# A change to a kernel

A Trainium2 kernel in raw Bass. Each change is traced through the code before it is run; then its result is given, and at the end why.

## The inputs

From the reference program:

~~~python
kernel_name = 'mk_adaln_ffn_d2_seqx_r8_0a114b'
~~~

The reference program's inputs, by name, type and shape:

~~~text
x: float32 [32, 32, 256]
cond_2048: float32 [32, 256]
L0_cond_b: float32 [256]
L0_ffn_attn_norm_w: float32 [256]
L0_ffn_q_w: float32 [2048, 256]
L0_ffn_k_w: float32 [512, 256]
L0_ffn_v_w: float32 [512, 256]
L0_ffn_o_w: float32 [256, 2048]
L0_ffn_q_norm_w: float32 [128]
L0_ffn_k_norm_w: float32 [128]
L0_ffn_ffn_norm_w: float32 [256]
L0_ffn_gate_w: float32 [8, 256]
L0_ffn_wg: float32 [8, 176, 256]
L0_ffn_wu: float32 [8, 176, 256]
L0_ffn_wd: float32 [8, 256, 176]
L1_cond_ada_w: float32 [256, 1536]
L1_cond_ada_b: float32 [1536]
L1_cond_qkv_w: float32 [256, 6144]
L1_cond_qkv_b: float32 [6144]
L1_cond_out_w: float32 [2048, 256]
L1_cond_out_b: float32 [256]
L1_cond_ffn_w1: float32 [256, 1024]
L1_cond_ffn_b1: float32 [1024]
L1_cond_ffn_w2: float32 [1024, 256]
L1_cond_ffn_b2: float32 [256]
L1_ffn_A: float32 [8, 64, 256]
L1_ffn_B: float32 [8, 256, 64]
L1_ffn_Wr: float32 [8, 256]
L1_ffn_br: float32 [8]
~~~

## The kernel

This version passes the check below. Parts that the changes do not touch are left out, as marked.

~~~python
from contextlib import ExitStack
import numpy as np
import concourse.bass as bass
from concourse import mybir
ALU = mybir.AluOpType
ACT = mybir.ActivationFunctionType
F32 = mybir.dt.float32
U32 = mybir.dt.uint32
F32R = mybir.dt.float32r
AX_X = mybir.AxisListType.X
P = 128
D = 256
DH = 128
DK = D // P
BATCH, SEQ = 32, 32
TOK = BATCH * SEQ
TILES = TOK // P
BT = P // SEQ
HQ, HKV = 16, 4
REP = HQ // HKV
BANK = 512
CHUNKS = TOK // BANK
CB = BANK // SEQ
CT = BANK // P
# ... lines 25 to 28 left out
MI = EI // P
GROUPS = HQ // 4
MLP = 4 * D
MM = MLP // P
RANK = 64
ER = NE * RANK
MR = ER // P
NADA = 6 * DK
# ... lines 37 to 41 left out
SS = 3
# ... lines 43 to 55 left out
def build_program(nc, x_tok, x_T, cond_T, cols, consts, rope_w, w_qkv0, w_o0, w_gate0, w_moe, w_ada,
                  w_attn1, w_ffn1, w_lora, w_r, out):
    with ExitStack() as ctx:
        def sb(name, shape, dt=F32):
            return ctx.enter_context(nc.sbuf_tensor(name, shape, dt))
        def sem(name):
            return ctx.enter_context(nc.semaphore(name))
# ... lines 63 to 68 left out
        ada = sb("ada", [P, NADA, BATCH])
        xT = sb("xT", [P, DK, TOK])
        yT = sb("yT", [P, DK, TOK])
# ... lines 72 to 78 left out
        strm_hi = sb("strm_hi", [P, SS, 4, P], F32R)
        strm_lo = sb("strm_lo", [P, SS, 4, P], F32R)
        raw_s = sb("raw_s", [P, SS * STREAM])
        work = sb("work", [P, 9728])
        bd = sb("bd", [P, 2, 16, BT, SEQ])
        pT = sb("pT", [P, HQ, SEQ])
        sm_s = sb("sm_s", [P, 16, SEQ])
        sm_e = sb("sm_e", [P, 16, SEQ])
# ... lines 87 to 100 left out
        ps = ctx.enter_context(nc.psum_tensor("ps", [P, 8, BANK], F32))
        comb_dram = nc.dram_tensor("comb_dram", [2, NE, TOK], F32, kind="Internal").ap()
        def c_(name, k=0, n=1):
            return col[:, COLS[name][0] + k:COLS[name][0] + k + n]
# ... lines 105 to 115 left out
        def carve(sizes):
            at, found = 0, []
# ... lines 118 to 124 left out
        PAIR = 2
# ... lines 126 to 143 left out
        qT1, kT1 = carve([4 * BANK, 4 * BANK])
        v1_ = work[:, 8 * BANK:16 * BANK]
        v1 = v1_.rearrange("p (r t n) -> p r t n", r=2, t=CT)
# ... lines 147 to 162 left out
        def flat(ap):
            return ap.rearrange("p a b -> p (a b)")
        def f32(ap):
            return ap.bitcast(F32)
        def batches(ap, n):
            return ap.rearrange("p (b l) -> p b l", b=n)
        def over(ap, n):
            return ap.unsqueeze(len(ap.shape)).broadcast_to([*ap.shape, n])
# ... lines 171 to 190 left out
        s_out1 = sem("out1")
# ... lines 192 to 202 left out
        s_piece_hi = sem("piece_hi")
        s_slice_hi = sem("slice_hi")
        s_squares = sem("squares")
        s_yrstd = sem("yrstd")
        s_s0_taken = sem("s0_taken")
# ... lines 208 to 214 stand in the diff
        s_ln2st = sem("ln2st")
        s_l2rstd = sem("l2rstd")
        s_xturn = sem("xturn")
        s_toep = sem("toep")
        s_y_act = sem("y_act")
# ... lines 220 to 242 left out
        s_xT1_copied = sem("xT1_copied")
        s_s1 = sem("s1")
        s_q1_copied = sem("q1_copied")
        s_pv1 = sem("pv1")
        s_pv1_hi = sem("pv1_hi")
        s_s1_shifted = sem("s1_shifted")
# ... lines 249 to 269 left out
        s_ada_ready = sem("ada_ready")
# ... lines 271 to 277 left out
        s_x1_ready = sem("x1_ready")
        s_z_ready = sem("z_ready")
        s_xn1_ready = sem("xn1_ready")
        s_pv1_lo = sem("pv1_lo")
# ... lines 282 to 286 left out
        s_bd1 = sem("bd1")
# ... lines 288 to 294 left out
        QK = NPROJ - 1
        ORDER = (QK - 1, *range(QK - 1), QK)
        QK_BANK = (2, 3, 0, 1, 2)
        Y_FIRST, Y_REST = slice(0, 2), slice(2, TILES)
        U = GROUPS * CHUNKS
# ... lines 300 to 303 left out
        HD = DH // 2
# ... lines 305 to 311 left out
        def parts_of(n, f):
# ... lines 313 to 315 left out
            return strm_hi[:, f % SS], strm_lo[:, f % SS]
        def conv_out(q, b, tiles):
            c, s = divmod(q, PAIR)
            rows = slice(SEQ * b, SEQ * (b + 1))
            src = ps[SEQ * q:SEQ * (q + 1), 4:8, :].rearrange("p e (i t b) -> p e i t b", i=SEQ // 2, b=BT)
            dst = hid[rows].rearrange("p t (e s i c) -> p s c e i t", e=4, s=PAIR, c=2)
            return dst[:, s, c, :, :, tiles], src[:, :, :, tiles, b]
# ... lines 323 to 328 stand in the diff
            return (s_out1, 4 * (u + 1)) if s == 3 else (s_proj1, 12 * u + 4 * (s + 1))
        @block.sync
        def _(sp):
            sp.dma_start(col[:], cols).then_inc(ld_cols, 16)
            sp.dma_start(cst[:], consts).then_inc(ld_consts, 16)
            sp.dma_start(xT[:], x_T).then_inc(ld_x, 16)
# ... lines 335 to 353 left out
            def spread(dst, layer, m, width, done_sem, s=slice(0, TOK)):
                lo, at = m * P, 0
                parts = []
                while at < P:
                    e = (lo + at) // width
                    n = min(P - at, (e + 1) * width - lo - at)
                    parts.append((e, at, n))
                    at += n
                if len(parts) == 1:
                    e, at, n = parts[0]
                    parts = [(e, 0, n // 2), (e, n // 2, n - n // 2)]
                for e, at, n in parts:
                    sp.dma_start(dst[at:at + n, :], comb_dram[layer, e:e + 1, s].broadcast_to([n, s.stop - s.start])).then_inc(done_sem, 16)
# ... lines 367 to 388 left out
            for f in range(SS, MM + MR - 1):
                sp.wait_ge(s_slice_lo, MI + f - SS + 1)
                src = w_ffn1[f] if f < MM else w_lora[f - MM]
                sp.dma_start(raw_t[:, f % SS, 0:2 * D], src).then_inc(ld_slice[f % SS], 16)
# ... lines 393 to 405 left out
        def _(pool):
            G = nc.gpsimd
            done = [0]
            def link(ins):
                done[0] += 1
                ins.then_inc(s_pool_chain, 1)
                pool.wait_ge(s_pool_chain, done[0])
            def inv_root(dst, src, n, scale, eps, done_sem):
                link(G.tensor_scalar(dst, src, scale, eps, ALU.mult, ALU.add))
                G.tensor_tensor(dst, dst, half[:, 0:n], ALU.pow).then_inc(done_sem, 1)
            def piece_lo(i, raw, slot):
                pool.wait_ge(s_piece_hi, i + 1)
                G.tensor_tensor(flat(w_lo[:, slot]), raw, flat(f32(w_hi[:, slot])),
                                ALU.subtract).then_inc(s_piece_lo, 1)
            def slice_lo(n, f, parts, last=True):
                pool.wait_ge(s_slice_hi, n + 1)
                hi, lo = parts_of(n, f)
                ins = G.tensor_tensor(flat(lo[:, 0:parts, :]), raw_t[:, f % SS, 0:parts * P],
                                      flat(f32(hi[:, 0:parts, :])), ALU.subtract)
                if last:
                    ins.then_inc(s_slice_lo, 1)
            link(G.memset(half[:], -0.5))
            pool.wait_ge(s_toep, BT)
            for i in range(NPROJ):
                piece_lo(i, raw0(i), i)
            def stats0(t):
# ... lines 432 to 435 left out
                for a, n in ((0, HKV), (HKV, HQ)):
# ... lines 437 to 440 left out
                    dst = nrt[:, t % 2, a:a + n]
                    link(G.tensor_scalar(dst, ssq[:, t % 2, a:a + n], r, r, ALU.mult, ALU.mult))
                    link(G.tensor_scalar(dst, dst, 1.0 / DH, 1e-6, ALU.mult, ALU.add))
                    link(G.tensor_tensor(dst, dst, half[:, 0:n], ALU.pow))
                    G.tensor_scalar(nrm[:, t % 2, a:a + n], dst, r, 1.0 if a == 0 else DH ** -0.5,
# ... lines 446 to 454 stand in the diff
            def moe_slice_lo(f):
                slice_lo(f, f, 4, last=False)
                G.tensor_tensor(down_lo[:, f % SS, :], raw_t[:, f % SS, 2 * D:3 * D], f32(down_hi[:, f % SS, :]),
                                ALU.subtract).then_inc(s_slice_lo, 1)
            for f in range(SS):
# ... lines 460 to 464 left out
            def mod_lo(n, t, src, done_sem):
                pool.wait_ge(s_mod_hi, n + 1)
                G.tensor_tensor(act_lo[:, :, t * P:(t + 1) * P], src.rearrange("p (m n) -> p m n", m=DK),
                                f32(act_hi[:, :, t * P:(t + 1) * P]), ALU.subtract).then_inc(done_sem, 1)
            for c in range(CHUNKS):
                for t in range(c * CT, (c + 1) * CT + 2):
# ... lines 471 to 473 left out
                    if t >= c * CT + 2:
                        mod_lo(t - 2, t - 2, mt[:, t % 2, :], s_xn1_ready)
# ... lines 476 to 493 left out
            G.tensor_tensor(flat(strm_lo[:, MM % SS, 2:4, :]), raw_t[:, 0, 2 * D:3 * D],
                            flat(f32(strm_hi[:, MM % SS, 2:4, :])), ALU.subtract).then_inc(s_slice_lo, 1)
# ... lines 496 to 498 left out
        def _(act):
            A = nc.scalar.activation
            squares = [0]
            def square(src, n, total):
                if squares[0] >= 3:
                    act.wait_ge(s_squares, squares[0] - 2)
                A(junk[:, squares[0] % 3, 0:n], src, ACT.Square, accum_out=total).then_inc(s_squares, 1)
                squares[0] += 1
            def piece_hi(i, raw_slot, slot):
                act.wait_ge(ld_piece[raw_slot], 16 * ((i - NPROJ) // RAWS + 2))
                A(flat(w_hi[:, slot]), raw_p[:, raw_slot, :], ACT.Copy).then_inc(s_piece_hi, 1)
            def slice_hi(n, f, parts, last=True):
                uses = f // SS + 1 if n < MI else (MI - 1 - f % SS) // SS + 1 + f // SS + 1
                act.wait_ge(ld_slice[f % SS], 16 * uses)
                ins = A(flat(parts_of(n, f)[0][:, 0:parts, :]), raw_t[:, f % SS, 0:parts * P], ACT.Copy)
                if last:
                    ins.then_inc(s_slice_hi, 1)
            def moe_slice_hi(f):
                slice_hi(f, f, 4, last=False)
                A(down_hi[:, f % SS, :], raw_t[:, f % SS, 2 * D:3 * D], ACT.Copy).then_inc(s_slice_hi, 1)
# ... lines 519 to 522 left out
            act.dma_start(shifts[SEQ * (BT - 1):P, 0:run - SEQ], flat_w(BT - 1, run - SEQ)).then_inc(ld_shifts, 16)
            edge_w = bass.AP(tensor=cols.tensor, offset=cols.offset + (P - 1) * NCOLS + COLS["convw"][0] + SEQ,
                             ap=[[1, SEQ], [1, SEQ]])
            act.dma_start(shifts[SEQ * (BT - 1):P, run - SEQ:run], edge_w).then_inc(ld_shifts, 16)
            def piece0_hi(i):
                act.wait_ge(ld_piece[i] if i < RAWS else ld_late[i - RAWS], 16)
                A(flat(w_hi[:, i]), raw0(i), ACT.Copy).then_inc(s_piece_hi, 1)
            def take_conv(tiles):
                for q in range(PAIR):
                    for b in range(BT):
                        A(*conv_out(q, b, tiles), ACT.Copy).then_inc(s_y_act, 1)
            def take_y(t):
                act.wait_ge(s_ytok_T, t + 1)
                for m in range(DK):
                    A(act_hi[:, m, t * P:(t + 1) * P], ps[:, Y_BANK, m * P:(m + 1) * P], ACT.Copy,
                      scale=c_("anw", m)).then_inc(s_yhi, 1)
            def square_y(t):
                square(hid[:, t, :], D, stat[:, t:t + 1])
            def exp0(t):
                act.wait_ge(s_s0_shifted, t + 1)
                A(sm_e[:], sm_s[:], ACT.Exp).then_inc(s_e0, 1)
            def take_proj(t, k):
                n = NPROJ * t + k
                act.wait_ge(s_proj0, n + 1)
                src = ps[:, k % 4, :]
                if k == NPROJ - 1:
# ... lines 549 to 551 left out
                    A(v0[:, t % 2, :], src, ACT.Copy, scale=stat[:, 8 + t:9 + t]).then_inc(s_v0_ready, 1)
# ... lines 553 to 557 left out
                A(raw[:, k, :], src, ACT.Copy).then_inc(s_raw_ready, 1)
                if k == 0 and t >= 1:
                    exp0(t - 1)
                at = 4 * k
                for h in range(4):
                    square(src[:, h * DH:(h + 1) * DH], DH, ssq[:, t % 2, at + h:at + h + 1])
            def take_qkT(t):
                if t >= 1:
                    act.wait_ge(s_s0, t)
                for k in range(QK):
                    f = QK * t + k
                    act.wait_ge(s_qkT_in_psum, f + 1)
                    A(qkT[:, k * BANK:(k + 1) * BANK], ps[:, QK_BANK[k], :], ACT.Copy).then_inc(s_qkT_copied, 1)
# ... lines 571 to 574 left out
            def take_pv0(t):
                if t >= 1:
                    act.wait_ge(s_o0_head, HQ * t)
                for b in range(BT):
                    act.wait_ge(s_pv0, BT * t + b + 1)
# ... lines 580 to 611 left out
            A(rt[:, 2], rt[:, 1], ACT.Exp).then_inc(s_gexp, 1)
            moe_slice_hi(1)
            moe_slice_hi(2)
            def hidden_hi(n):
# ... lines 616 to 618 left out
                A(hid_hi[:, n % 2, :], hm[:, n % 3, :], ACT.Copy).then_inc(s_hm_hi, 1)
            def gate(n):
# ... lines 621 to 623 left out
                A(sg[:, n % 2, :], ps[:, 4 + 2 * (n % 2), :], ACT.Silu).then_inc(s_sg_ready, 1)
# ... lines 625 to 627 left out
            for c in range(CHUNKS):
                A(cmbT[0:NE, c * BANK:(c + 1) * BANK], ps[0:NE, 2 + c, :], ACT.Copy).then_inc(s_combT_ready, 1)
# ... lines 630 to 642 left out
            def take_x1(t):
                act.wait_ge(s_zT, t + 1)
                src = ps[:, 6 + t % 2, 0:D].rearrange("p (m n) -> p m n", m=DK)
                A(xT[:, :, t * P:(t + 1) * P], src, ACT.Copy).then_inc(s_xT1_copied, 1)
            def mod_hi(n, t, src):
                act.wait_ge(s_mod, n + 1)
                A(act_hi[:, :, t * P:(t + 1) * P], src.rearrange("p (m n) -> p m n", m=DK),
                  ACT.Copy).then_inc(s_mod_hi, 1)
            def take_proj1(u):
                j = u // CHUNKS
                for k in range(12):
# ... lines 654 to 660 left out
                    src = ps[:, n % 2, :]
                    if k < 8:
                        if k == 0 and u >= 1:
                            act.wait_ge(s_s1, u)
                        dst, b = (qT1, "bq") if k < 4 else (kT1, "bk")
                        h = k % 4
                        A(dst[:, h * BANK:(h + 1) * BANK], src, ACT.Identity,
# ... lines 668 to 685 stand in the diff
            for t in range(CT + 1):
                if t < CT:
                    take_x1(t)
                if t >= 1:
                    mod_hi(t - 1, t - 1, mt[:, (t - 1) % 2, :])
            for u in range(U + 1):
                if u < U:
# ... lines 693 to 695 left out
                if u < U:
                    act.wait_ge(s_s1_shifted, u + 1)
                    A(sm_e[:], sm_s[:], ACT.Exp, scale=DH ** -0.5).then_inc(s_e1, 1)
# ... lines 699 to 701 left out
                if u < U:
# ... lines 703 to 707 left out
                if u == U - 1:
                    act.wait_ge(s_proj1, 12 * (U - 2))
                    act.wait_ge(s_out1, 4 * (U - 2))
                    for f in range(4):
                        slice_hi(MI + f, f, 4)
            for t in range(CT):
                act.wait_ge(s_x2T, t + 1)
                A(x2s[:, t, :], ps[:, 2 + t % 2, 0:D], ACT.Copy).then_inc(s_x2s_copied, 1)
            act.wait_ge(s_out1, 4 * U)
# ... lines 717 to 720 left out
            for t in range(CT, TILES):
                act.wait_ge(s_x2T, t + 1)
                A(x2s[:, t, :], ps[:, 2 + t % 2, 0:D], ACT.Copy).then_inc(s_x2s_copied, 1)
            for n, (m, c) in enumerate(FFN):
# ... lines 725 to 730 left out
                A(g32[:, n % 2, :], ps[:, 4 + n % 4, :], ACT.Gelu, bias=c_("b1", m)).then_inc(s_gelu, 1)
# ... lines 732 to 734 left out
                A(w_hi2[:, n % 4, :], g32[:, n % 2, :], ACT.Copy).then_inc(s_ghi, 1)
                if n in (4, 6):
                    slice_hi(MI + n // 2 + 4, n // 2 + 4, 4)
                if n == 8:
                    slice_hi(MI + MM, MM, 2)
                    act.wait_ge(ld_tail, 32)
                    A(flat(strm_hi[:, MM % SS, 2:4, :]), raw_t[:, 0, 2 * D:3 * D], ACT.Copy).then_inc(s_slice_hi, 1)
                if n in (10, 12):
                    slice_hi(MI + MM + n // 2 - 4, MM + n // 2 - 4, 2)
            def x4_hi(c):
                s = slice(c * BANK, (c + 1) * BANK)
                for m in range(DK):
                    act.wait_ge(s_x4_ready, DK * c + m + 1)
                    A(act_hi[:, m, s], xT[:, m, s], ACT.Copy).then_inc(s_x4_hi, 1)
            def router_exp(c):
                act.wait_ge(s_rsh, c + 1)
                A(rt[:, 2, c * CT:(c + 1) * CT], rt[:, 1, c * CT:(c + 1) * CT], ACT.Exp).then_inc(s_rexp, 1)
            def take_ups(first, end):
                for n in range(first, end):
                    act.wait_ge(s_lora_up, n + 1)
                    A(h1[:, n, :], ps[:, 4 + n % 4, :], ACT.Copy).then_inc(s_up_copied, 1)
            def take_selT(c):
                act.wait_ge(s_selT_psum, CT * (c + 1))
                A(selT[0:NE, c * BANK:(c + 1) * BANK], ps[0:NE, c, :], ACT.Copy).then_inc(s_selT_ready, 1)
# ... lines 759 to 768 left out
        def _(dve):
            done = [0]
            V = nc.vector
            def link(ins):
                done[0] += 1
                ins.then_inc(s_dve_chain, 1)
                dve.wait_ge(s_dve_chain, done[0])
# ... lines 776 to 782 left out
            for m in range(DK):
                for c in range(CHUNKS):
                    s = slice(c * BANK, (c + 1) * BANK)
                    V.transpose(yT[:, m, s], xT[:, m, s]).then_inc(s_xturn, 1)
            dve.wait_ge(ld_shifts, 16 * (BT + 1))
            every = "p i m l -> p (i m) l"
            for r in range(4):
                i = slice(r * SEQ // 4, (r + 1) * SEQ // 4)
                n = DK * SEQ // 4
                src = shifts.rearrange("p (i m l) -> p i m l", i=SEQ, m=DK)[:, i].rearrange(every)[:, :, ::-1]
                dst = toep[:, i].rearrange("p i m s l -> p (i m) s l")
# ... lines 794 to 799 left out
            def y_lo(t):
                dve.wait_ge(s_yhi, DK * (t + 1))
                s = slice(t * P, (t + 1) * P)
                for m in range(DK):
                    V.scalar_tensor_tensor(act_lo[:, m, s], ps[:, Y_BANK, m * P:(m + 1) * P], c_("anw", m),
                                           f32(act_hi[:, m, s]), ALU.mult, ALU.subtract).then_inc(s_ylo, 1)
# ... lines 806 to 816 left out
            def rope(t):
                for k in range(QK):
                    m = QK * t + k
                    at = (k + 1) % QK
                    dve.wait_ge(s_raw_ready, QK * t + at + 1)
                    src = raw[:, at, :]
# ... lines 823 to 825 left out
                    if k == QK - 1:
                        dve.wait_ge(s_nrm_ready, 2 * t + 1)
                        link(V.tensor_tensor(kn.rearrange("p (h d) -> p h d", h=4), src.rearrange("p (h d) -> p h d", h=4),
                                             over(nrm[:, t % 2, 0:HKV], DH), ALU.mult))
                        src = kn
                        i = 2
                    s4 = src.rearrange("p (h d) -> p h d", h=4)
# ... lines 833 to 835 left out
                    V.tensor_tensor(q4, s4, rep(tables[:, i, :], 4), ALU.mult)
                    link(V.tensor_tensor(r4.rearrange(halves, x=2), s4.rearrange(halves, x=2)[:, :, ::-1, :],
                                         rep(tables[:, i + 1, :], 4).rearrange(halves, x=2), ALU.mult))
                    V.tensor_tensor(q4, q4, r4, ALU.add).then_inc(s_roped, 1)
                    dve.wait_ge(s_roped, m + 1)
            def softmax_ratio(e_sem, e_count):
                dve.wait_ge(e_sem, e_count)
                link(V.tensor_reduce(sm_d[:], sm_e[:], AX_X, ALU.add))
                link(V.reciprocal(sm_r[:], sm_d[:]))
                link(V.tensor_tensor(sm_e[:], sm_e[:], over(sm_r[:], SEQ), ALU.mult))
            def softmax0_tail(t):
                softmax_ratio(s_e0, t + 1)
                if t >= 1:
                    dve.wait_ge(s_pv0, BT * t)
# ... lines 850 to 860 stand in the diff
                V.tensor_tensor(sm_s[:], ps[:, 4, :].rearrange("p (h k) -> p h k", h=HQ),
                                over(nrm[:, t % 2, HKV:HKV + HQ], SEQ), ALU.mult).then_inc(s_s0_taken, 1)
                dve.wait_ge(s_s0_taken, t + 1)
                link(V.tensor_reduce(sm_m[:], sm_s[:], AX_X, ALU.max))
                V.tensor_tensor(sm_s[:], sm_s[:], over(sm_m[:], SEQ), ALU.subtract).then_inc(s_s0_shifted, 1)
# ... lines 866 to 871 left out
            def to_h2(t):
                dve.wait_ge(s_hnT, t + 1)
                s = slice(t * P, (t + 1) * P)
                for m in range(DK):
                    V.tensor_scalar(h2[:, m, s], ps[:, t % 3, m * P:(m + 1) * P], c_("fnw", m), None,
# ... lines 877 to 879 left out
                V.tensor_tensor(act_lo[:, :, s], h2[:, :, s], f32(act_hi[:, :, s]), ALU.subtract).then_inc(s_h2_ready, 1)
            for s in range(TILES + 1):
                if s >= 1:
                    softmax0_head(s - 1)
                    if s == TILES:
                        for t in range(3):
                            norm_h(t)
                    softmax0_tail(s - 1)
                if s < TILES:
# ... lines 889 to 896 stand in the diff
                if s == TILES:
                    for t in range(TILES - 2):
                        to_h2(t)
                        if t + 3 < TILES - 1:
                            norm_h(t + 3)
                if s < TILES - 1:
                    y_lo(s + 1)
                if s >= 1:
                    dve.wait_ge(s_o0_head, HQ * s)
                    dve.wait_ge(s_squares, (4 * QK + 1) * (s - 1) + 1)
                    V.tensor_tensor(hid[:, s - 1, :], ps[:, 7, 0:D], hid[:, s - 1, :], ALU.add).then_inc(s_hid_attn, 1)
# ... lines 908 to 910 left out
            def shifted(logits, bias, g=slice(0, TILES)):
                src = logits
                if bias is not None:
                    link(V.tensor_tensor(rt[:, 0, g], logits, rep(bias, g.stop - g.start), ALU.add))
                    src = rt[:, 0, g]
                link(V.tensor_reduce(bst[:, g, 0], src, AX_X, ALU.max))
                return V.tensor_tensor(rt[:, 1, g], src, over(bst[:, g, 0], NE), ALU.subtract)
            def probs(g=slice(0, TILES)):
                link(V.tensor_reduce(bst[:, g, 1], rt[:, 2, g], AX_X, ALU.add))
                link(V.reciprocal(bst[:, g, 2], bst[:, g, 1]))
                link(V.tensor_tensor(rt[:, 3, g], rt[:, 2, g], over(bst[:, g, 2], NE), ALU.mult))
                for t in range(g.start, g.stop):
                    ins = V.max(rt[:, 4, t, :], rt[:, 3, t, :])
                link(ins)
                for t in range(g.start, g.stop):
                    ins = V.max_index(ridx[:, t, :], rt[:, 4, t, :], rt[:, 3, t, :])
                link(ins)
                link(V.tensor_copy(rt[:, 5, g], ridx[:, g]))
            def one_hot(dst, k, g=slice(0, TILES)):
# ... lines 930 to 942 left out
            V.tensor_tensor(rt[:, 9], rt[:, 7], rt[:, 8], ALU.add).then_inc(s_comb, 1)
            def weigh(n):
# ... lines 945 to 952 left out
                V.tensor_tensor(hid_lo[:, n % 2, :], hm[:, n % 3, :], f32(hid_hi[:, n % 2, :]),
                                ALU.subtract).then_inc(s_hm_ready, 1)
# ... lines 955 to 965 left out
            def residual1(a):
# ... lines 967 to 970 left out
                V.tensor_tensor(xres[:, t2, :], xres[:, t2, :], hid[:, t2, :], ALU.add).then_inc(s_x1_ready, 1)
            def ln_stats(src, t, done_sem):
                link(V.bn_stats(bst[:, t, 0:6], src))
                V.bn_aggr(bst[:, t, 6:8], bst[:, t, 0:6]).then_inc(done_sem, 1)
            def ln_apply(dst, src, t, r, done_sem):
                V.tensor_scalar(dst, src, bst[:, t, 6:7], stat[:, r + t:r + t + 1], ALU.subtract,
                                ALU.mult).then_inc(done_sem, 1)
            def modulate(src, n, t, dst, ring, scale, shift, done_sem):
                four = "p (m b l) -> p m b l"
                b4 = slice(BT * t, BT * (t + 1))
                m4 = dst.rearrange(four, m=DK, b=BT)
                if t >= ring:
                    dve.wait_ge(done_sem, t - ring + 1)
                link(V.tensor_tensor(m4, src.rearrange(four, m=DK, b=BT),
                                     over(ada[:, scale * DK:(scale + 1) * DK, b4], SEQ), ALU.mult))
                V.tensor_tensor(m4, m4, over(ada[:, shift * DK:(shift + 1) * DK, b4], SEQ), ALU.add).then_inc(s_mod, 1)
            def ln1(tiles):
                a = tiles[0]
                for t in range(a, a + CT + 2):
                    if t < a + CT:
                        if t % 2 == 0:
                            residual1(t // 2)
                        dve.wait_ge(s_x1_ready, t // 2 + 1)
# ... lines 994 to 998 left out
                        ln_apply(z[:, (t - 1) % 2, :], xres[:, t - 1, :], t - 1, 32, s_z_ready)
                    if t >= a + 2:
                        dve.wait_ge(s_zT, t - 1)
                        modulate(ps[:, 4 + t % 2, 0:D], t - 2, t - 2, mt[:, t % 2, :], 2, 1, 0, s_xn1_ready)
            ln1(range(0, CT))
# ... lines 1004 to 1018 stand in the diff
                for m in range(DK):
                    dst, src = yT[:, m, c * BANK:(c + 1) * BANK], ps[:, 6 + m, :]
                    if j == 0:
                        ins = V.tensor_copy(dst, src)
# ... lines 1023 to 1032 stand in the diff
                dve.wait_ge(s_xT1_copied, TILES)
                for m in ms:
                    gated(yT[:, m, c * BANK:(c + 1) * BANK], 2, "outb", c, m).then_inc(s_x2_ready, 1)
            def hidden_lo(n):
                dve.wait_ge(s_ghi, n + 1)
                V.tensor_tensor(w_lo2[:, n % 4, :], g32[:, n % 2, :], f32(w_hi2[:, n % 4, :]),
                                ALU.subtract).then_inc(s_glo, 1)
# ... lines 1040 to 1056 left out
            for u in range(U + 1):
                if u >= 1:
                    low_heads(u - 1, (0, 1))
                if u == U:
                    residual2(0, (0,))
                if u < U:
                    softmax1_head(u)
                if u >= 1:
                    low_heads(u - 1, (2,))
                if u == U:
                    residual2(0, (1,))
# ... lines 1068 to 1075 stand in the diff
                if u >= 1:
                    add_out(u - 1)
            residual2(1, range(DK))
            norm2(1)
            for n in range(2, NF):
                hidden_lo(n)
            def router1(c):
                g = slice(c * CT, (c + 1) * CT)
                dve.wait_ge(s_rlog, CT * (c + 1))
                shifted(ps[:, c, 0:CT * NE].rearrange("p (t e) -> p t e", t=CT), c_("br", 0, NE), g).then_inc(s_rsh, 1)
# ... lines 1086 to 1088 left out
                V.scalar_tensor_tensor(rt[:, 9, g], rt[:, 7, g], 1.0 / RANK, over(rt[:, 4, g, 0], NE), ALU.mult,
                                       ALU.mult).then_inc(s_wsel, 1)
            dve.wait_ge(s_x2_ready, DK * CHUNKS)
            for c in range(CHUNKS):
                s = slice(c * BANK, (c + 1) * BANK)
# ... lines 1094 to 1098 left out
                for m in range(DK):
                    dve.wait_ge(s_x4_hi, DK * c + m + 1)
                    V.tensor_tensor(act_lo[:, m, s], xT[:, m, s], f32(act_hi[:, m, s]),
                                    ALU.subtract).then_inc(s_x4_split, 1)
            router1(1)
            def add_lora(c):
                dve.wait_ge(s_hmk_used, MR * (c + 1))
                for a in range(c * CT // 2, (c + 1) * CT // 2):
                    t2 = slice(2 * a, 2 * a + 2)
                    V.tensor_tensor(xres[:, t2, :], ps[:, (a + 2) % 4, :].rearrange("p (b n) -> p b n", b=2),
                                    xres[:, t2, :], ALU.add).then_inc(s_y_ready, 1)
# ... lines 1110 to 1120 left out
        def _(pe):
            mm = nc.tensor.matmul
# ... lines 1123 to 1133 left out
            for m in range(DK):
                for g in range(PAIR):
                    for r in range(2):
                        at = r * BANK // 2
                        for q in range(2 * PAIR):
                            c, s = divmod(q, PAIR)
                            pick = ident.rearrange("p (g s i c) -> p g s c i", g=PAIR, s=PAIR, c=2)[:, g, s, c]
                            dst = ps[SEQ * q:SEQ * (q + 1), 4 + PAIR * m + g, at:at + BANK // 2]
# ... lines 1142 to 1144 left out
            for i in range(SEQ):
# ... lines 1146 to 1148 left out
                for m in range(DK):
                    for g in range(PAIR):
                        rows = slice(2 * SEQ * g, 2 * SEQ * (g + 1))
                        at = i // 2 * BATCH
# ... lines 1153 to 1156 left out
            def conv_taken(rounds):
                pe.wait_ge(s_y_act, PAIR * BT * rounds)
                pe.wait_ge(s_y_dve, PAIR * BT * rounds)
# ... lines 1160 to 1194 left out
            def scores0(t):
                if t == 0:
                    pe.wait_ge(s_ada_ready, 1)
                    pe.wait_ge(s_mask_ready, 2)
                if t >= 1:
                    pe.wait_ge(s_s0_taken, t)
                    pe.wait_ge(s_pv0_copied, BT * t)
# ... lines 1202 to 1211 left out
            def pv0(t):
# ... lines 1213 to 1216 left out
                for j in range(HKV):
                    for b in range(BT):
                        rows = slice(SEQ * b, SEQ * (b + 1))
# ... lines 1220 to 1225 left out
            def oproj(t):
                pe.wait_ge(s_pv0_copied, BT * (t + 1))
# ... lines 1228 to 1255 left out
            for s in range(TILES + 1):
                if s < TILES:
                    proj(s, range(NPROJ - 2 if s >= 1 else NPROJ))
                if s == 0:
# ... lines 1260 to 1265 left out
                    last.then_inc(s_ada_mm, 1)
# ... lines 1267 to 1292 left out
            def halves(slice_parts, part, s):
                hi, lo = slice_parts
# ... lines 1295 to 1332 left out
            def turn_z(t):
                pe.wait_ge(s_z_ready, t + 1)
                if t >= 2:
                    pe.wait_ge(s_mod, t - 1)
                    pe.wait_ge(s_xT1_copied, t - 1)
# ... lines 1338 to 1341 left out
                last.then_inc(s_zT, 1)
            def proj1(u):
                j, c = divmod(u, CHUNKS)
                s = slice(c * BANK, (c + 1) * BANK)
                pe.wait_ge(s_xn1_ready, CT * (c + 1))
# ... lines 1347 to 1357 stand in the diff
                        h = slice((k % 4) * DH, (k % 4 + 1) * DH)
                        terms = [(w_hi[:, w, m, h], w_lo[:, w, m, h], act_hi[:, m, s], act_lo[:, m, s]) for m in range(DK)]
                    else:
                        t = tokens(c * CT + k - 8)
# ... lines 1362 to 1388 stand in the diff
                i = 4 * (u // CHUNKS) + 3
                w = i % WSLOTS
                pe.wait_ge(s_pv1_lo, n + 1)
                if h == 0:
                    pe.wait_ge(s_piece_lo, NPROJ + i + 1)
                    if u >= 1:
                        pe.wait_ge(s_acc1, DK * u)
                for m in range(DK):
                    at = (h % 2) * D + m * P
                    last = split_mm(ps[:, 6 + m, :], [(w_hi[:, w, h // 2, at:at + P], w_lo[:, w, h // 2, at:at + P],
                                                       flat(strm_hi[:, n % SS]), flat(strm_lo[:, n % SS]))],
                                    start=(h == 0), stop=(h == 3))
                last.then_inc(s_out1, 1)
            def turn_x2(c):
                pe.wait_ge(s_x2_ready, DK * (c + 1))
                for t in range(c * CT, (c + 1) * CT):
                    if t >= 2:
                        pe.wait_ge(s_x2s_copied, t - 1)
                    if t in (4, 5):
                        pe.wait_ge(s_mod, TILES + t - 1)
                    for m in range(DK):
                        last = nc.tensor.transpose(ps[:, 2 + t % 2, m * P:(m + 1) * P], xT[:, m, tokens(t)], ident)
                    last.then_inc(s_x2T, 1)
# ... lines 1412 to 1427 left out
            pe.wait_ge(s_x1_ready, 1)
            for t in range(CT):
                keep_warm((14, 14, 6, 14)[t], 0)
                turn_z(t)
            keep_warm(16, 0)
            pe.wait_ge(s_x1_ready, 2)
# ... lines 1434 to 1461 stand in the diff
                keep_warm((4, 8, 8, 18)[t], 5)
            def ffn_up(n):
                m, c = FFN[n]
                s = slice(c * BANK, (c + 1) * BANK)
                if c == 0:
# ... lines 1467 to 1471 left out
            def ffn_down(n):
                m, c = FFN[n]
                pe.wait_ge(s_glo, n + 1)
                hi, lo = parts_of(MI + m, m)
                for d in range(DK):
                    last = split_mm(ps[:, 2 * c + d, :], [(hi[:, DK + d, :], lo[:, DK + d, :],
# ... lines 1478 to 1480 left out
            for n in range(NF + 2):
                if n == 3:
                    ffn_down(1)
                if n == 2:
                    pe.wait_ge(s_acc1, DK * U)
                if n < NF:
                    ffn_up(n)
                if n == 0:
                    keep_warm(14, 1)
                    turn_x2(1)
# ... lines 1491 to 1509 left out
            def lora_up(n):
# ... lines 1511 to 1518 left out
                f, part = (MM, DK) if m == MR - 1 else (MM + m, 0)
                split_mm(ps[:, 4 + n % 4, :], halves(parts_of(MI + f, f), part, s)).then_inc(s_lora_up, 1)
            def lora_down(n):
                m, c = LORA[n]
                pe.wait_ge(s_hmk_ready, n + 1)
                rows = raw_t[:, 1, 2 * D:3 * D] if m == MR - 1 else raw_t[:, (MM + m) % SS, D:2 * D]
# ... lines 1525 to 1555 left out
        np.tile(causal, (BT, 1)), np.tile(np.arange(NE), (P, 1))], axis=1).astype(np.float32)
def kernel(**inputs):
# ... lines 1558 to 1562 left out
    turn = np.roll(np.arange(DH), -(DH // 2))
# ... lines 1564 to 1604 left out
~~~

## The check

Each version is built for the chip and then run in the instruction-level simulator with its race detector on. The run must end, and the outputs must be finite and agree with the reference within bounds. A version can fail by a data race, a semaphore race, a deadlock, NaN or inf, wrong values, a read of memory that it has not written, or a refusal by the build. The simulator fills memory that was never written with NaN and refuses most reads of bytes that still belong to an earlier tile.

## Change 1, to the kernel above

~~~diff
--- before.py
+++ after.py
@@ -208,7 +208,6 @@
         s_roped = sem("roped")
         s_nrm_ready = sem("nrm_ready")
         s_ada_mm = sem("ada_mm")
-        s_bd_zero = sem("bd_zero")
         s_frstd = sem("frstd")
         s_lnst = sem("lnst")
         s_lrstd = sem("lrstd")
@@ -323,6 +322,12 @@
         def raw0(i):
             return raw_p[:, i, :] if i < RAWS else raw_x[:, i - RAWS, :]
         Y_BANK = 3
+        def heads_out(u, h):
+            n = 4 * u + h
+            at = (h // 2) * D
+            src = ps[:, 2 + 2 * (h % 2):4 + 2 * (h % 2), at:at + D]
+            hi, lo = (flat(w[:, n % SS]).rearrange("p (i n) -> p i n", i=2) for w in (strm_hi, strm_lo))
+            return src, hi, lo
         def piece_free(i):
             j, s = divmod(i - WSLOTS, 4)
             u = CHUNKS * j + CHUNKS - 1
@@ -446,9 +451,6 @@
                                     ALU.mult, ALU.mult).then_inc(s_nrm_ready, 1)
             for t in range(TILES):
                 stats0(t)
-                if t == 0:
-                    pool.wait_ge(s_ada_mm, 1)
-                    G.memset(bd[:], 0.0).then_inc(s_bd_zero, 1)
             for t, n in ((0, TILES - 1), (TILES - 1, 1)):
                 pool.wait_ge(s_squares, (4 * QK + 1) * TILES + t + n)
                 inv_root(stat[:, 24 + t:24 + t + n], stat[:, 16 + t:16 + t + n], n, 1.0 / D, 1e-6, s_frstd)
@@ -668,18 +670,18 @@
                           bias=c_(b, 4 * j + h)).then_inc(s_q1_copied, 1)
                     else:
                         if k == 8 and u >= 2:
-                            act.wait_ge(s_pv1, 4 * (u - 1))
+                            act.wait_ge(s_pv1, 2 * (u - 1))
                         A(v1[:, u % 2, k - 8, :], src, ACT.Copy).then_inc(s_q1_copied, 1)
                 if u == 0:
                     mod_hi(TILES - 1, TILES - 1, mt[:, 1, :])
             def take_pv1(u, heads):
                 for h in heads:
                     n = 4 * u + h
-                    act.wait_ge(s_pv1, n + 1)
+                    act.wait_ge(s_pv1, 2 * (u + 1))
                     if n >= SS:
                         act.wait_ge(s_out1, n - SS + 1)
-                    A(flat(strm_hi[:, n % SS]), ps[:, 4 + n % 2, :], ACT.Identity,
-                      bias=c_("bv", 4 * (u // CHUNKS) + h)).then_inc(s_pv1_hi, 1)
+                    src, hi, _ = heads_out(u, h)
+                    A(hi, src, ACT.Identity, bias=c_("bv", 4 * (u // CHUNKS) + h)).then_inc(s_pv1_hi, 1)
             act.wait_ge(s_hm_used, NM)
             for i in range(RAWS, WSLOTS):
                 piece_hi(NPROJ + i, i % RAWS, i)
@@ -850,11 +852,9 @@
                 V.transpose(flat(pT[:]), flat(sm_e[:])).then_inc(s_bd0, 1)
             def softmax1_tail(u):
                 softmax_ratio(s_e1, u + 1)
-                if u >= 2:
-                    dve.wait_ge(s_pv1, 4 * (u - 1))
-                for b in range(BT):
-                    rows = slice(SEQ * b, SEQ * (b + 1))
-                    V.transpose(bd[rows, u % 2, :, b, :], sm_e[rows]).then_inc(s_bd1, 1)
+                if u >= 1:
+                    dve.wait_ge(s_pv1, 2 * u)
+                V.transpose(flat(pT[:]), flat(sm_e[:])).then_inc(s_bd1, 1)
             def softmax0_head(t):
                 dve.wait_ge(s_nrm_ready, 2 * t + 2)
                 dve.wait_ge(s_s0, t + 1)
@@ -889,8 +889,14 @@
                     rope(s)
                 if s == 0:
                     dve.wait_ge(s_ada_mm, 1)
-                    V.tensor_tensor(ada[:], ps[:, 4, 0:NADA * BATCH].rearrange("p (n b) -> p n b", n=NADA),
-                                    over(c_("adab", 0, NADA), BATCH), ALU.add).then_inc(s_ada_ready, 1)
+                    link(V.tensor_tensor(ada[:], ps[:, 4, 0:NADA * BATCH].rearrange("p (n b) -> p n b", n=NADA),
+                                         over(c_("adab", 0, NADA), BATCH), ALU.add))
+                    for m in range(DK):
+                        n = 2 * DK + m
+                        src = ps[:, 4, n * BATCH:(n + 1) * BATCH].rearrange("p (c a i) -> p c i a", c=CHUNKS, i=2)
+                        dst = ada[:, n, :].rearrange("p (c i a) -> p c i a", c=CHUNKS, i=2)
+                        ins = V.tensor_scalar(dst, src, c_("adab", n), None, ALU.add)
+                    ins.then_inc(s_ada_ready, 1)
                     dve.wait_ge(s_ada_ready, 1)
                     for i in (DK, 4 * DK):
                         link(V.tensor_scalar(ada[:, i:i + DK, :], ada[:, i:i + DK, :], 1.0, None, ALU.add))
@@ -1004,15 +1010,16 @@
             ln1(range(CT, TILES))
             def softmax1_head(u):
                 dve.wait_ge(s_s1, u + 1)
-                s4 = ps[:, 2, :].rearrange("p (h k) -> p h k", h=16)
+                s4 = ps[:, 0, :].rearrange("p (h k) -> p h k", h=16)
                 link(V.tensor_reduce(sm_m[:], s4, AX_X, ALU.max))
                 V.tensor_tensor(sm_s[:], s4, over(sm_m[:], SEQ), ALU.subtract).then_inc(s_s1_shifted, 1)
             def low_heads(u, heads):
                 for h in heads:
                     n = 4 * u + h
                     dve.wait_ge(s_pv1_hi, n + 1)
-                    V.scalar_tensor_tensor(flat(strm_lo[:, n % SS]), ps[:, 4 + n % 2, :], c_("bv", 4 * (u // CHUNKS) + h),
-                                           flat(f32(strm_hi[:, n % SS])), ALU.add, ALU.subtract).then_inc(s_pv1_lo, 1)
+                    src, hi, lo = heads_out(u, h)
+                    V.scalar_tensor_tensor(lo, src, c_("bv", 4 * (u // CHUNKS) + h), f32(hi), ALU.add,
+                                           ALU.subtract).then_inc(s_pv1_lo, 1)
             def add_out(u):
                 j, c = divmod(u, CHUNKS)
                 dve.wait_ge(s_out1, 4 * (u + 1))
@@ -1023,10 +1030,15 @@
                     else:
                         ins = V.tensor_tensor(dst, src, dst, ALU.add)
                     ins.then_inc(s_acc1, 1)
+            def halved(ap):
+                return ap.rearrange("p (a i q) -> p i a q", i=2, q=SEQ)
             def gated(acc, gate, bias, c, m):
                 s = slice(c * BANK, (c + 1) * BANK)
                 link(V.scalar_tensor_tensor(batches(yT[:, m, s], CB), batches(acc, CB), c_(bias, m),
                                             over(ada[:, gate * DK + m, CB * c:CB * (c + 1)], SEQ), ALU.add, ALU.mult))
+                if gate == 2:
+                    part = yT[:, m, s].rearrange("p (i a q) -> p i a q", i=2, q=SEQ)
+                    return V.tensor_tensor(halved(xT[:, m, s]), halved(xT[:, m, s]), part, ALU.add)
                 return V.tensor_tensor(xT[:, m, s], xT[:, m, s], yT[:, m, s], ALU.add)
             def residual2(c, ms):
                 dve.wait_ge(s_acc1, DK * (U - CHUNKS + c + 1))
@@ -1068,8 +1080,6 @@
                 if u >= 1:
                     low_heads(u - 1, (3,))
                 if u < U:
-                    if u == 0:
-                        dve.wait_ge(s_bd_zero, 1)
                     softmax1_tail(u)
                 if u == U:
                     norm2(0)
@@ -1347,11 +1357,15 @@
                 for k in range(12):
                     if u == 0 and k in Z_BEHIND:
                         turn_z(CT + Z_BEHIND.index(k))
+                    if k >= 10 and u >= 1:
+                        pv1(u - 1, k - 10)
                     n = 12 * u + k
                     i = 4 * j + k // 4
                     w = i % WSLOTS
                     if k % 4 == 0:
                         pe.wait_ge(s_piece_lo, NPROJ + i + 1)
+                    if k == 0 and u >= 1:
+                        pe.wait_ge(s_s1_shifted, u)
                     if n >= 2:
                         pe.wait_ge(s_q1_copied, n - 1)
                     if k < 8:
@@ -1362,27 +1376,37 @@
                         terms = [(act_hi[:, m, t], act_lo[:, m, t], w_hi[:, w, m, :], w_lo[:, w, m, :]) for m in range(DK)]
                     split_mm(ps[:, n % 2, :], terms).then_inc(s_proj1, 1)
             def scores1(u):
-                pe.wait_ge(s_q1_copied, 12 * u + 8)
-                if u >= 1:
-                    pe.wait_ge(s_s1_shifted, u)
+                pe.wait_ge(s_q1_copied, 12 * u + 11)
                 for h in range(4):
                     for t in range(CT):
                         for b in range(BT):
                             q = h * BANK + t * P + b * SEQ
                             k = 4 * h + t
-                            last = mm(ps[b * SEQ:(b + 1) * SEQ, 2, k * SEQ:(k + 1) * SEQ], qT1[:, q:q + SEQ],
+                            last = mm(ps[b * SEQ:(b + 1) * SEQ, 0, k * SEQ:(k + 1) * SEQ], qT1[:, q:q + SEQ],
                                       kT1[:, q:q + SEQ], start=True, stop=True)
                 last.then_inc(s_s1, 1)
-            def pv1(u, h):
-                n = 4 * u + h
-                if h == 0:
+            def pv1(u, turn):
+                if turn == 1:
+                    pe.wait_ge(s_pv1, 2 * u + 1)
+                else:
+                    if u == 0:
+                        pe.wait_ge(s_xn1_ready, TILES)
+                        pe.wait_ge(s_xT1_copied, TILES)
+                        pe.wait_ge(s_x1_ready, 4)
                     pe.wait_ge(s_q1_copied, 12 * (u + 1))
-                    pe.wait_ge(s_bd1, BT * (u + 1))
-                if n >= 2:
-                    pe.wait_ge(s_pv1_lo, n - 1)
-                for t in range(CT):
-                    last = mm(ps[:, 4 + n % 2, t * P:(t + 1) * P], v1[:, u % 2, t, h * DH:(h + 1) * DH],
-                              bd[:, u % 2, 4 * h + t].rearrange("p b q -> p (b q)"), start=True, stop=True)
+                    pe.wait_ge(s_bd1, u + 1)
+                    if u >= 1:
+                        pe.wait_ge(s_pv1_lo, 4 * u)
+                for pair in range(2):
+                    for t in range(CT):
+                        for b in range(BT):
+                            odd_head = (b // 2 + turn) % 2
+                            h = 2 * pair + odd_head
+                            rows = slice(SEQ * b, SEQ * (b + 1))
+                            at = pair * D + t * 2 * SEQ + (b // 2) * SEQ
+                            last = mm(ps[:, 2 + 2 * odd_head + b % 2, at:at + SEQ],
+                                      v1[rows, u % 2, t, h * DH:(h + 1) * DH], pT[rows, 4 * h + t, :],
+                                      start=True, stop=True)
                 last.then_inc(s_pv1, 1)
             def out1(u, h):
                 n = 4 * u + h
@@ -1434,28 +1458,19 @@
             for u in range(U + 1):
                 if u < U:
                     proj1(u)
-                if u == 1:
-                    pe.wait_ge(s_xn1_ready, TILES)
-                    pe.wait_ge(s_xT1_copied, TILES)
                 if u == U:
                     keep_warm(22, 3)
-                if u >= 1:
                     pv1(u - 1, 0)
                     pv1(u - 1, 1)
                 if u < U:
-                    if u == 0:
-                        pe.wait_ge(s_x1_ready, 4)
                     scores1(u)
                 if u >= 1:
-                    out1(u - 1, 0)
-                    pv1(u - 1, 2)
-                    out1(u - 1, 1)
-                    pv1(u - 1, 3)
-                    out1(u - 1, 2)
-                    if u == U:
-                        pe.wait_ge(s_s1_shifted, U)
-                        turn_x2(0)
-                    out1(u - 1, 3)
+                    for h in range(4):
+                        if u == U and h == 3:
+                            pe.wait_ge(s_s1_shifted, U)
+                            pe.wait_ge(s_pv1_lo, 4 * U)
+                            turn_x2(0)
+                        out1(u - 1, h)
             pe.wait_ge(s_q1_copied, 12 * U)
             for t in range(CT):
                 turn_z2((t,))
~~~

### Trace

1. The hunks in order.
- `s_bd_zero` is removed.
- `heads_out` is new: it returns a PSUM view over banks 2-3 or 4-5 and views of `strm_hi`/`strm_lo`.
- Pool's `memset(bd)` and its `s_ada_mm` wait go.
- ACT: the `s_pv1` thresholds become 2 per unit, and `take_pv1` uses `heads_out`.
- `softmax1_tail` does one transpose into `pT`, with `s_bd1` +1.
- `ada` rows `2*DK+m` are rewritten permuted.
- `softmax1_head` reads bank 0; `low_heads` uses `heads_out`.
- `gated` gets a permuted add for gate 2.
- The DVE wait on `s_bd_zero` goes.
- `proj1` calls `pv1` at k=10 and 11 and gains an `s_s1_shifted` wait.
- `scores1` moves to bank 0. `pv1` uses 32-row tiles over banks 2-5.
- The main loop is reordered, with an added `s_pv1_lo` wait before `turn_x2(0)`.

2. Removed names. `s_bd_zero` had one increment (Pool) and one wait (DVE), and both go. No printed line reads `bd` any more. Pool's dropped `s_ada_mm` wait guarded only the memset. This closes on the printed lines.

3. `pv1` operands. lhsT is `v1[rows, u % 2, t, h*DH:...]`, 32 by 128; rhs is `pT[rows, 4*h+t, :]`, 32 by 32. Both start at partition 32b. The output is 128 by 32 and holds channels by queries. `V.transpose(flat(pT[:]), flat(sm_e[:]))` turns each 32x32 block, so block 4h+t in rows b is keys by queries. It matches the block order k = 4h+t of `scores1`.

4. Do two row tiles meet in one bank? Turn 0: b=0 gives odd_head 0, bank 2; b=1 bank 3; b=2 odd_head 1, bank 4; b=3 bank 5. Turn 1: b=0 bank 4, b=1 bank 5, b=2 bank 2, b=3 bank 3. Within a turn each bank has one row tile. Between turns stands `pe.wait_ge(s_pv1, 2 * u + 1)`. The Trainium skill, in its TensorE page, says matmuls complete in program order, so the increment on the last covers turn 0. The next unit's turn 0 waits `s_pv1_lo, 4*u`. Every matmul has start=True and there is no accumulation, so cleared bits do no harm.

5. Coverage. Columns are pair*256 + t*64 + (b//2)*32, so two pairs fill 512 columns, and both odd_head values are met for each b over the two turns. `heads_out` for h=3: at=256, banks 4:6, shape [P,2,256]. Every byte read was written. The hi view is also [P,2,256].

6. Token order. Position in the stream is i*256 + (2t + b//2)*32 + q with i = b%2, so a = 2t + b//2 and batch = 4t+b = 2a+i. `out1` carries this order into `yT`. `part` reads (i a q), and `halved(xT)` reads (a i q) as i a q: the same batch. The gate: src "(c a i) -> c i a" puts batch 16c+2a+i at position 16c+8i+a, which is where `over(ada[...])` reads it. The +1 loop touches rows DK.. and 4*DK.., not 2*DK... Values agree. The first full write is linked before the rewrite, and `s_ada_ready` comes after both.

7. Bank 0. `scores1(u)` waits `s_q1_copied, 12*u+11`, covering n through 12u+10, the last bank 0 projection (12u+11 is odd, bank 1). `proj1(u+1)` k=0 waits `s_s1_shifted, u+1`, so both DVE reads are over. For u=1 that is softmax1_head(0), reached after ln1, whose last four tiles come from `turn_z` inside proj1(0). No cycle.

8. Banks 2-5 at first use. pv1(0,0) waits `s_x1_ready, 4`, `s_xn1_ready, TILES` and `s_xT1_copied, TILES`, so the modulate reads of banks 4 and 5 and the residual1 reads are done. `keep_warm(22, 3)`, if 3 is a bank, follows out1(U-2, 3), which waited on the low part of that head; the readers are finished.

9. Deadlock, middle trip u=2. PE at k=10 needs `s_bd1` 2 from tail(1), which needs exp(1), low_heads(0,3) and `s_pv1` 2. These belong to iteration 1 on each engine. low_heads(0,3) needs ACT head 3, which waits `s_out1` 1, issued after scores1(1). Then ACT needs `s_pv1` 4 for unit 1, incremented at k=11. ACT's calls in its loop are left out; with projections taken first, as the old PE order demanded, nothing circles. ACT's v1 reuse at u=2 waits `s_pv1, 2`, exactly pv1(0).

10. `pT` reuse. tail(u) waits `s_pv1, 2*u`, so pv1(u-1) has read it. For u=0, DVE had already waited `s_o0_head, HQ*TILES`, behind the last pv0.

11. ACT against DVE on the same banks. Head 0 and head 2 share banks 2-3. Is ACT's read for head 2 ordered after DVE's low for head 0? Previously pv1 for n waited `s_pv1_lo, n-1`, which ordered them. Now head n waits only `s_pv1, 2*(u+1)` and `s_out1, n-SS+1`, which proves low n-3, not n-2. For u<U, the exp wait on `s_s1_shifted` sits behind low_heads (0,1) on DVE and may separate heads 0 and 2, depending on calls left out. At u=U there is no exp, so hi of head 2 can overlap low of head 0 on banks 2-3. Both are reads, so no bytes are changed. The skill's PSUM page counts read against read in one bank and quadrant as a collision on the chip. Whether this check's detector does is not shown. This remains open and is the main doubt.

12. `strm` slots. hi for n overwrites slot n%3 after out1 of n-3: closed by `s_out1, n-SS+1`. The order of low n-3 follows from that out1's wait on `s_pv1_lo`.

13. End. `turn_x2(0)` writes banks 2 and 3 after `s_pv1_lo, 4*U`. Head 3's low needs hi of head 3, which needs out1(U-1,0), already issued; residual2(0) needs add_out(U-2), earlier on DVE. It proceeds, and no reader remains in the banks. out1(U-1,3) then runs.

14. Operand legality. The DVE low op has one PSUM tensor input and an SBUF pointer scalar; PSUM reads over two banks are plain steps of 512. The gated add has three free dims, as rope already uses.

15. Weighing. Values, permutation, slots and waits hold. The riskiest new access is row-tiled PE writing into banks 2-5, closed by `pe.wait_ge(s_pv1, 2 * u + 1)`. A remaining possible fault is the unordered ACT/DVE read pair on banks 2-3 at the last unit, which would show as a bank conflict if reads are checked. The forecast is a pass, with B as the alternative.

Verdict before the run: it passes the check (chance of passing: 66 in 100).

### Result

The version failed with a data race.

~~~text
PsumBankConflict: PSUM bank conflict (core 0): DVE READ(ps) and the earlier Activation READ(ps) both use PSUM bank 2, partitions 0-31, and nothing orders them: the earlier instruction is Activation instruction #587 and engine DVE is only synchronized with Activation instructions through #585.
Prior Instruction I-1950 : ACT Activation wait:S[out1]>=28 out=[dt.float32r@strm_hi_set:[[1536, 128], [1, 512]]] in=[dt.float32@ps_set+1280:[[4096, 128], [512, 2], [1, 256]], dt.float32@col_set+128:[[150, 128], [1, 1]], 1, 0] func=ActivationFunctionType.Identity  update:S[pv1_hi]++1
Current Instruction I-3258 : DVE TensorScalarPtr wait:S[pv1_hi]>=29 out=[dt.float32r@strm_lo_set+512:[[1536, 128], [1, 512]]] in=[dt.float32@ps_set+1024:[[4096, 128], [512, 2], [1, 256]], dt.float32@col_set+126:[[150, 128], [1, 1]], dt.float32@strm_hi_set+512:[[1536, 128], [1, 512]]] op0=AluOpType.add reverse0=False op1=AluOpType.subtract reverse1=False apply_transpose=False is_tensor_scalar_addr=False is_scalar_tensor_tensor=True is_tensor_tensor_scan=False negate_second_output=False  update:S[pv1_lo]++1
~~~

## Trying a fix

Step 11 found it. The Activation read at `ps_set+1280`, waiting `out1` 28, is head 30; the DVE read at `ps_set+1024`, waiting `pv1_hi` 29, is head 28. `take_pv1` needs `s_pv1_lo` at n - 1 directly.

~~~diff
--- before.py
+++ after.py
@@ -679,4 +679,6 @@
                     n = 4 * u + h
                     act.wait_ge(s_pv1, 2 * (u + 1))
+                    if n >= 2:
+                        act.wait_ge(s_pv1_lo, n - 1)
                     if n >= SS:
                         act.wait_ge(s_out1, n - SS + 1)
~~~

Head n is now read by ACT only after DVE has finished head n - 2 on the same bank pair, while `s_pv1_hi` orders the two reads of one head. The old `pv1` imposed this threshold on ACT through PE, and low n - 2 needs only earlier ACT heads, so a cycle is unlikely. The main risk is a second fault behind this one in the last unit, around `turn_x2(0)` or the left-out tail. Chance of passing: 87 in 100.

The patched version passed the check.

The run confirms that waiting for low n - 2 removes the conflict; it was not run on a chip. The wait cures the fault and gives up only the overlap of a head's ACT read with DVE's read two heads earlier. For heads 0 and 1 it adds no order, since `pe.wait_ge(s_pv1_lo, 4 * u)` implies it. "needs only earlier ACT heads" is false: before the low parts of unit `u`, DVE runs `add_out(u - 1)`, which waits on PE's `s_out1`.

## Why change 1 failed

The rule that decides the case is in the Trainium skill's PSUM page: two engines on one bank and quadrant need an order, read against read and disjoint columns included. Before the change, `pv1` waited `s_pv1_lo, n - 1` for each head, and ACT waited `s_pv1, n + 1`. On a chip, reads that overlap would bring a collision error and mostly wrong read data.

The trace in hindsight. Step 11 found the pair, with the right wait arithmetic and the right unit, then left it open: "Whether this check's detector does is not shown." Step 15 made it conditional, "if reads are checked", and forecast a pass.

That doubt should have weighed towards a failure, since step 11 itself cites the PSUM page on reads against reads. Step 15's "waits hold" was false for this pair, since no wait orders it. "Both are reads, so no bytes are changed" also carried too much weight: by that page colliding readers mostly get wrong data.

The printed code pointed to the last unit: the exp wait stands under `if u < U:`, and the deleted `pe.wait_ge(s_pv1_lo, n - 1)` shows which order was lost. The calls of `take_pv1` are left out, so that no other wait orders the pair is known from the message.

To carry over. When per-head PSUM banks are merged so that several heads share one, check that each ScalarE read is ordered against VectorE's read of the earlier head in that bank, the last trip included. An unordered pair of reads by two engines on one bank and quadrant is a fault even at disjoint columns.
